# Recurrence split into two column halves, with rebuilt projection schedule, PSUM layout and startup loads

A Trainium2 kernel in raw Bass, reviewed for correctness before it was run.

## The reference

~~~python
import numpy as np
import jax
import jax.numpy as jnp
def _softmax(x, axis=-1):
    return jax.nn.softmax(x, axis=axis)
def _gelu(x):
    return jax.nn.gelu(x, approximate=True)
def _silu(x):
    return jax.nn.silu(x)
def _sigmoid(x):
    return jax.nn.sigmoid(x)
def _layernorm(x, axis=-1, eps=1e-05):
    m = jnp.mean(x, axis=axis, keepdims=True)
    v = jnp.var(x, axis=axis, keepdims=True)
    return (x - m) / jnp.sqrt(v + eps)
def _scatter_add(tgt, idx, src, axis=0):
    return tgt.at[idx].add(src)
def _segment_sum(src, seg, n):
    return jax.ops.segment_sum(src, seg, n)
kernel_name = 'mk_cond_resid_d2_seqx_r2_10ffca'
def setup_inputs(seed: int=0):
    np.random.seed(seed)
    _w = jnp.asarray
    def _rec_inputs():
        import jax
        import jax.numpy as jnp
        _rk = jax.random.key(seed)
        x = -7.109e-05 + 0.9999 * jax.random.normal(jax.random.fold_in(_rk, 1), (8, 1024, 512), jnp.float32)
        _lenS = 1024 - jax.random.randint(jax.random.fold_in(_rk, 7), (8,), 0, max(1, 1024 // 4) + 1, jnp.int32)
        _lenS2 = 1024 - jax.random.randint(jax.random.fold_in(_rk, 8), (8,), 0, max(1, 1024 // 4) + 1, jnp.int32)
        cond_1024 = -0.00356592 + 0.997978 * jax.random.normal(jax.random.fold_in(_rk, 11), (8, 512), jnp.float32)
        return (x, cond_1024)
    x, cond_1024 = _rec_inputs()
    def _L0_cond_setup():
        import jax, jax.numpy as jnp
        import numpy as np
        import math
        N, T, D, H = (128, 256, 512, 512)
        key = jax.random.key(seed)
        k1, k2, k3, k4 = jax.random.split(key, 4)
        x = jax.random.normal(k1, (N, T, D), dtype=jnp.float32)
        h0 = jax.random.normal(k2, (N, H), dtype=jnp.float32)
        Wx = jax.random.normal(k3, (D, H), dtype=jnp.float32) / math.sqrt(D)
        Wh = jax.random.normal(k4, (H, H), dtype=jnp.float32) / math.sqrt(H)
        b = jnp.zeros((H,), dtype=jnp.float32)
        return {'x': x, 'h0': h0, 'Wx': Wx, 'Wh': Wh, 'b': b}
    _L0_cond_all = _L0_cond_setup()
    _L0_cond_in = {k: v for k, v in _L0_cond_all.items() if k in ('Wx', 'Wh', 'b')}
    del _L0_cond_all
    def _L1_cond_setup():
        import jax, jax.numpy as jnp
        import numpy as np
        N, T, D, H = (128, 256, 512, 512)
        key = jax.random.key(seed)
        k1, k2, k3, k4 = jax.random.split(key, 4)
        x = jax.random.normal(k1, (N, T, D), dtype=jnp.float32)
        h0 = jax.random.normal(k2, (N, H), dtype=jnp.float32)
        Wx = jax.random.normal(k3, (D, H), dtype=jnp.float32) / np.sqrt(D)
        Wh = jax.random.normal(k4, (H, H), dtype=jnp.float32) / np.sqrt(H)
        b = jnp.zeros((H,), dtype=jnp.float32)
        return {'x': x, 'h0': h0, 'Wx': Wx, 'Wh': Wh, 'b': b}
    _L1_cond_all = _L1_cond_setup()
    _L1_cond_in = {k: v for k, v in _L1_cond_all.items() if k in ('Wx', 'Wh', 'b')}
    del _L1_cond_all
    return {'x': x, 'cond_1024': cond_1024, 'L0_cond_Wx': _L0_cond_in['Wx'], 'L0_cond_Wh': _L0_cond_in['Wh'], 'L0_cond_b': _L0_cond_in['b'], 'L1_cond_Wx': _L1_cond_in['Wx'], 'L1_cond_Wh': _L1_cond_in['Wh'], 'L1_cond_b': _L1_cond_in['b']}
def reference(x, cond_1024, L0_cond_Wx, L0_cond_Wh, L0_cond_b, L1_cond_Wx, L1_cond_Wh, L1_cond_b):
    import jax
    import jax.numpy as jnp
    def _L0_cond_ref(x, h0, Wx, Wh, b):
        import jax, jax.numpy as jnp
        import numpy as np
        import math
        N, T, D, H = (128, 256, 512, 512)
        xW = jnp.einsum('ntd,dh->nth', x, Wx) + b
        def step(h_prev, xw_t):
            h_next = jnp.tanh(h_prev @ Wh + xw_t)
            return (h_next, h_next)
        _, hs = jax.lax.scan(step, h0, jnp.swapaxes(xW, 0, 1))
        return jnp.swapaxes(hs, 0, 1)
    def _L1_cond_ref(x, h0, Wx, Wh, b):
        import jax, jax.numpy as jnp
        import numpy as np
        N, T, D, H = (128, 256, 512, 512)
        xW = jnp.einsum('ntd,dh->tnh', x, Wx) + b
        def step(h, xw_t):
            h_next = jnp.tanh(h @ Wh + xw_t)
            return (h_next, h_next)
        _, hs = jax.lax.scan(step, h0, xW)
        return jnp.swapaxes(hs, 0, 1)
    x = x + _L0_cond_ref(x, cond_1024, L0_cond_Wx, L0_cond_Wh, L0_cond_b)
    x = x + _L1_cond_ref(x, cond_1024, L1_cond_Wx, L1_cond_Wh, L1_cond_b)
    return x
_drawn_inputs = setup_inputs
def setup_inputs(seed=0):
    import zlib
    import numpy as np
    out = dict(_drawn_inputs(seed))
    spreads = {'L0_cond_b': (0.0, 0.1), 'L1_cond_b': (0.0, 0.1)}
    factors = {}
    for name, (base, spread) in spreads.items():
        noise = np.random.default_rng([zlib.crc32(name.encode()), seed]).standard_normal(out[name].shape)
        drawn = base * np.exp(spread * noise) if base else spread * noise
        out[name] = jnp.asarray(drawn.astype(out[name].dtype))
    for name, factor in factors.items():
        out[name] = (out[name] * factor).astype(out[name].dtype)
    return out
~~~

## The kernel before

This version passed the check below.

~~~python
from contextlib import ExitStack
import numpy as np
import concourse.bass as bass
from concourse import mybir
F32 = mybir.dt.float32
BF16 = mybir.dt.bfloat16
ALU = mybir.AluOpType
ACT = mybir.ActivationFunctionType
AX = mybir.AxisListType
P = 128
B, T, D = 8, 1024, 512
KC = D // P
TC = 32
NCH = T // TC
COLS = KC * B
PARTS = 3
RING = 8
GROUP = 4
DMA = 16
PROJ_STEPS = 6
BEHIND = TC + PROJ_STEPS + 2
FIRST_DUAL = 2
END = NCH + 2
TURN = 2
TURNS = (NCH - FIRST_DUAL) // TURN - 1
AFTER = FIRST_DUAL + TURN * TURNS
BLOCKS = KC * KC
PROJ = [[(1, n) for n in range(BLOCKS) if 1 + n * PROJ_STEPS // BLOCKS == s]
        + [(0, n) for n in range(BLOCKS) if 1 + PROJ_STEPS + n * (TC - 3 - PROJ_STEPS) // BLOCKS == s]
        for s in range(TC)]
class Edge:
    def __init__(self, sem, taken):
        self.sem, self.taken, self.base = sem, taken, 0
    def wait(self, eng, n):
        if n > self.base:
            eng.wait_ge(self.sem, n - self.base)
    def settle(self, eng, slot):
        n = max(self.taken(slot), 0)
        if n > self.base:
            eng.sem_inc(self.sem, self.base - n)
        self.base = n
    def jump(self, slot):
        self.base = self.taken(slot)
def stretches(eng, slot, edges):
    def settle(at):
        for e in edges:
            e.settle(eng, at)
    for i in range(FIRST_DUAL):
        slot(i)
    settle(FIRST_DUAL)
    with eng.Fori(0, TURNS, 1):
        for i in range(FIRST_DUAL, FIRST_DUAL + TURN):
            slot(i)
        settle(FIRST_DUAL + TURN)
    for e in edges:
        e.jump(AFTER)
    for i in range(AFTER, END):
        slot(i)
def build(nc, x, h_init, weights, out):
    ctx = ExitStack()
    with ctx:
        def sb(name, shape, dt=F32):
            return ctx.enter_context(nc.sbuf_tensor(name, shape, dt))
        def sem(name):
            return ctx.enter_context(nc.semaphore(name))
        def upper(ap):
            return ap.bitcast(BF16).rearrange("p (n two) -> p n two", two=2)[:, :, 1]
        LAYERS = (0, 1)
        wx = [sb(f"wx{l}", [P, KC, D]) for l in LAYERS]
        wh = [sb(f"wh{l}", [P, KC * D]) for l in LAYERS]
        wh_rest = [sb(f"wh_rest{l}", [P, KC * D]) for l in LAYERS]
        wh_part = [sb(f"wh_part{l}", [P, PARTS, KC, D], BF16) for l in LAYERS]
        bias = [sb(f"bias{l}", [P, KC]) for l in LAYERS]
        h = [sb(f"h{l}", [P, RING, PARTS, COLS]) for l in LAYERS]
        z = [sb(f"z{l}", [P, COLS]) for l in LAYERS]
        x_in = [sb(f"x_in{i}", [P, TC, COLS]) for i in range(2)]
        x_mid = [sb(f"x_mid{i}", [P, TC, COLS]) for i in range(2)]
        x_out = [sb(f"x_out{i}", [P, TC, COLS]) for i in range(2)]
        xw = [[sb(f"xw{l}_{i}", [P, TC, COLS]) for i in range(2)] for l in LAYERS]
        ps_rec = [[ctx.enter_context(nc.psum_tensor(f"ps_rec{l}_{i}", [P, 512], F32))
                   for i in range(2)] for l in LAYERS]
        ps_proj = [ctx.enter_context(nc.psum_tensor(f"ps_proj{m}", [P, 512], F32)) for m in range(KC)]
        s_wx = [sem(f"wx_loaded{l}") for l in LAYERS]
        s_wh = [sem(f"wh_loaded{l}") for l in LAYERS]
        s_split = [sem(f"wh_split{l}") for l in LAYERS]
        s_small = sem("small_loaded")
        s_placed = sem("first_xw_placed")
        def steps(l):
            return lambda s: TC * s - BEHIND * l
        def edges(name, taken):
            return [Edge(sem(f"{name}{l}"), taken(l)) for l in LAYERS]
        rec_done = edges("rec_done", steps)
        z_done = edges("z_done", steps)
        h_done = edges("h_done", steps)
        split_done = edges("split_done", steps)
        rest_done = edges("rest_done", steps)
        proj_done = edges("proj_done", lambda l: lambda s: KC * (s + 1 - 2 * l))
        xw_done = edges("xw_done", lambda l: lambda s: KC * (s + 1 - 2 * l))
        x_loaded = [Edge(sem(f"x_loaded{j}"), lambda s, j=j: DMA * (s // 2 + 1 - j)) for j in range(2)]
        mid_done = Edge(sem("mid_done"), lambda s: s - 1)
        mid_seen = Edge(sem("mid_seen"), None)
        out_done = Edge(sem("out_done"), None)
        out_free = [Edge(sem(f"out_free{j}"), lambda s, j=j: DMA * (s // 2 - j)) for j in range(2)]
        block = ctx.enter_context(nc.Block())
        def number(l, i, t):
            n = TC * i + t - BEHIND * l
            return n if 0 <= n < T else None
        def projected(l, i):
            c = i + 1 - 2 * l
            return c if 0 <= c < NCH else None
        @block.sync
        def _(sp):
            sp.dma_start(x_in[0][:, :, :], x[:, 0:TC, :]).then_inc(x_loaded[0].sem, DMA)
            sp.dma_start(wx[0][:, :, :], weights[0][0].rearrange("(k p) n -> p k n", p=P)).then_inc(s_wx[0], DMA)
            sp.dma_start(bias[0][:, :], weights[0][2]).then_inc(s_small, DMA)
            sp.dma_start(bias[1][:, :], weights[1][2]).then_inc(s_small, DMA)
            for l in LAYERS:
                sp.dma_start(h[l][:, RING - 1, 0, :], h_init).then_inc(s_small, DMA)
            sp.dma_start(x_in[1][:, :, :], x[:, TC:2 * TC, :]).then_inc(x_loaded[1].sem, DMA)
            sp.dma_start(wx[1][:, :, :], weights[1][0].rearrange("(k p) n -> p k n", p=P)).then_inc(s_wx[1], DMA)
            for i in range(1, END):
                if i + 1 < NCH:
                    mid_seen.wait(sp, i)
                    sp.dma_start(x_in[(i + 1) % 2][:, :, :],
                                 x[:, (i + 1) * TC:(i + 2) * TC, :]).then_inc(
                                     x_loaded[(i + 1) % 2].sem, DMA)
                c = i - 2
                if c >= 0:
                    out_done.wait(sp, c + 1)
                    sp.dma_start(out[:, c * TC:(c + 1) * TC, :], x_out[c % 2][:, :, :]).then_inc(
                        out_free[c % 2].sem, DMA)
            for e in out_free:
                sp.wait_ge(e.sem, (1 + NCH // 2) * DMA - e.taken(AFTER))
        @block.tensor
        def _(pe):
            def recur(l, n):
                split_done[l].wait(pe, n + 1)
                bank = ps_rec[l][n % 2][:, 0:PARTS * COLS].rearrange("p (s m b) -> p s m b", s=PARTS, m=KC)
                parts = h[l][:, (n - 1) % RING, :, :].bitcast(BF16).rearrange(
                    "p s (k b two) -> p s k b two", k=KC, two=2)
                for m in range(KC):
                    for k in range(KC):
                        for s in range(PARTS):
                            first = m == 0 and k == 0 and s == 0
                            last = m == KC - 1 and k == KC - 1 and s == PARTS - 1
                            mm = pe.matmul(bank[:, :, m, :], wh_part[l][:, s, k, m * P:(m + 1) * P],
                                           parts[:, :, k, :, 1], start=first, stop=last,
                                           skip_group_check=True)
                mm.then_inc(rec_done[l].sem, 1)
            def project(l, c, n):
                m, k = n // KC, n % KC
                if n == 0:
                    if l == 0:
                        x_loaded[c % 2].wait(pe, DMA * (c // 2 + 1))
                    else:
                        mid_done.wait(pe, c + 1)
                src = (x_mid if l else x_in)[c % 2][:, :, k * B:(k + 1) * B]
                mm = pe.matmul(ps_proj[m][:, 0:TC * B], wx[l][:, k, m * P:(m + 1) * P], src,
                               start=(k == 0), stop=(k == KC - 1))
                if k == KC - 1:
                    mm.then_inc(proj_done[l].sem, 1)
                elif l == 1 and n == 0:
                    mm.then_inc(mid_seen.sem, 1)
            def slot(i):
                for t in range(TC):
                    if (n := number(0, i, t)) is not None:
                        recur(0, n)
                    for l, block in PROJ[t]:
                        if (c := projected(l, i)) is not None:
                            project(l, c, block)
                    if (n := number(1, i, t)) is not None:
                        if n == 0:
                            pe.wait_ge(s_split[1], 1)
                        recur(1, n)
                    if (i, t) == (0, 0):
                        pe.wait_ge(s_wx[1], DMA)
            pe.wait_ge(s_wx[0], DMA)
            for n in range(BLOCKS):
                project(0, 0, n)
            pe.wait_ge(s_split[0], 1)
            pe.wait_ge(s_placed, 1)
            stretches(pe, slot, [*split_done, *x_loaded, mid_done])
        @block.scalar
        def _(act):
            def evacuate(l, c, m):
                proj_done[l].wait(act, KC * c + m + 1)
                act.activation(xw[l][c % 2][:, :, m * B:(m + 1) * B],
                               ps_proj[m][:, 0:TC * B].rearrange("p (t b) -> p t b", b=B),
                               ACT.Identity, bias=bias[l][:, m:m + 1]).then_inc(xw_done[l].sem, 1)
            def place(l, n):
                c = n // TC
                if n % TC == 0:
                    xw_done[l].wait(act, KC * (c + 1))
                return act.activation(ps_rec[l][n % 2][:, PARTS * COLS:(PARTS + 1) * COLS],
                                      xw[l][c % 2][:, n % TC, :], ACT.Copy)
            def tanh(l, n):
                z_done[l].wait(act, n + 1)
                act.activation(h[l][:, n % RING, 0, :], z[l][:, :], ACT.Tanh).then_inc(h_done[l].sem, 1)
            def slot(i):
                for t in range(TC):
                    for l, block in PROJ[t - 1] if t else []:
                        if block % KC == KC - 1 and (c := projected(l, i)) is not None:
                            evacuate(l, c, block // KC)
                    for l in LAYERS:
                        if (n := number(l, i, t + 1)) is not None:
                            place(l, n)
                    for l in LAYERS:
                        if (n := number(l, i, t)) is not None:
                            tanh(l, n)
            for l in LAYERS:
                act.dma_start(wh[l][:, :].rearrange("p (k n) -> p k n", k=KC),
                              weights[l][1].rearrange("(k p) n -> p k n", p=P)).then_inc(s_wh[l], DMA)
            act.wait_ge(s_small, 4 * DMA)
            for m in range(KC):
                evacuate(0, 0, m)
            place(0, 0).then_inc(s_placed, 1)
            stretches(act, slot, [*z_done, *proj_done, *xw_done])
        def split_wh(eng, l, step):
            flat = [wh_part[l][:, s, :, :].rearrange("p k n -> p (k n)") for s in range(PARTS)]
            eng.wait_ge(s_wh[l], DMA)
            eng.tensor_copy(flat[0], upper(wh[l][:, :]))
            eng.tensor_tensor(wh_rest[l][:, :], wh[l][:, :], upper(wh[l][:, :]), ALU.subtract).then_inc(step, 1)
            eng.wait_ge(step, 1)
            eng.tensor_copy(flat[1], upper(wh_rest[l][:, :]))
            eng.tensor_tensor(flat[2], wh_rest[l][:, :], upper(wh_rest[l][:, :]), ALU.subtract).then_inc(s_split[l], 1)
        s_own = [sem(f"wh_rest_done{l}") for l in LAYERS]
        @block.gpsimd
        def _(pool):
            split_wh(pool, 1, s_own[1])
        @block.vector
        def _(dve):
            def split_h(l, r, n):
                full, rest, last = (h[l][:, r, s, :] for s in range(PARTS))
                dve.tensor_tensor(rest, full, upper(full), ALU.subtract).then_inc(rest_done[l].sem, 1)
                rest_done[l].wait(dve, n)
                dve.tensor_tensor(last, rest, upper(rest), ALU.subtract).then_inc(split_done[l].sem, 1)
            def step(l, n):
                rec_done[l].wait(dve, n + 1)
                dve.tensor_reduce(z[l][:, :],
                                  ps_rec[l][n % 2][:, 0:(PARTS + 1) * COLS].rearrange("p (s c) -> p c s", c=COLS),
                                  AX.X, ALU.add).then_inc(z_done[l].sem, 1)
                h_done[l].wait(dve, n + 1)
                split_h(l, n % RING, n + 2)
            def group(n):
                return slice(n % TC + 1 - GROUP, n % TC + 1), slice(n % RING + 1 - GROUP, n % RING + 1)
            def sum_out(n):
                c, (g, r) = n // TC, group(n)
                if n % TC == GROUP - 1:
                    out_free[c % 2].wait(dve, DMA * (c // 2 + 1))
                op = dve.tensor_tensor(x_out[c % 2][:, g, :], x_mid[c % 2][:, g, :], h[1][:, r, 0, :], ALU.add)
                if n % TC == TC - 1:
                    op.then_inc(out_done.sem, 1)
            def sum_mid(n):
                c, (g, r) = n // TC, group(n)
                op = dve.tensor_tensor(x_mid[c % 2][:, g, :], x_in[c % 2][:, g, :], h[0][:, r, 0, :], ALU.add)
                if n % TC == TC - 1:
                    op.then_inc(mid_done.sem, 1)
            def slot(i):
                for t in range(TC):
                    for l in LAYERS:
                        if (n := number(l, i, t)) is not None:
                            step(l, n)
                    if (n := number(0, i, t - 1)) is not None and n % GROUP == GROUP - 1:
                        sum_mid(n)
                    if (n := number(1, i, t)) is not None and n % GROUP == GROUP - 1:
                        sum_out(n)
            for e in out_free:
                dve.sem_inc(e.sem, DMA)
            split_wh(dve, 0, s_own[0])
            dve.wait_ge(s_small, 4 * DMA)
            for l in LAYERS:
                split_h(l, RING - 1, 1)
            stretches(dve, slot, [*rec_done, *h_done, *rest_done, *out_free])
def kernel(x, cond_1024, L0_cond_Wx, L0_cond_Wh, L0_cond_b, L1_cond_Wx, L1_cond_Wh, L1_cond_b):
    import concourse.bacc as bacc
    from concourse.bass_utils import run_bass_kernel_spmd
    def by_feature(a):
        return np.ascontiguousarray(a)
    x, cond = np.asarray(x), np.asarray(cond_1024)
    arrays = {
        "x_t": by_feature(x.reshape(B, T, KC, P).transpose(3, 1, 2, 0).reshape(P, T, COLS)),
        "cond_t": by_feature(cond.reshape(B, KC, P).transpose(2, 1, 0).reshape(P, COLS)),
    }
    for l, (wx, wh, b) in enumerate(((L0_cond_Wx, L0_cond_Wh, L0_cond_b), (L1_cond_Wx, L1_cond_Wh, L1_cond_b))):
        arrays[f"wx{l}_in"] = np.ascontiguousarray(wx)
        arrays[f"wh{l}_in"] = np.ascontiguousarray(wh)
        arrays[f"b{l}_in"] = by_feature(np.asarray(b).reshape(KC, P).T)
    nc = bacc.Bacc("TRN2", target_bir_lowering=False, num_devices=1)
    ap = {n: nc.dram_tensor(n, a.shape, mybir.dt.from_np(a.dtype), kind="ExternalInput").ap()
          for n, a in arrays.items()}
    out = nc.dram_tensor("out_t", (P, T, COLS), F32, kind="ExternalOutput").ap()
    build(nc, ap["x_t"], ap["cond_t"], [(ap[f"wx{l}_in"], ap[f"wh{l}_in"], ap[f"b{l}_in"]) for l in (0, 1)], out)
    r = run_bass_kernel_spmd(nc, [arrays], core_ids=[0])
    got = np.asarray(r.results[0]["out_t"])
    return np.ascontiguousarray(got.reshape(P, T, KC, B).transpose(3, 1, 2, 0).reshape(B, T, D))
~~~

## The change

The change shortens the serial chain of each recurrence step by working in two halves of the hidden state. The sum, tanh and bf16 split run per half, so the tensor engine can start the next step's products on the first half while the second is still being split. Each layer now owns one PSUM bank per output half instead of one bank per step parity, and a new `placed` semaphore tells the tensor engine that the input term is in position. Projections are issued a whole output block at a time, layer 1 trails by 38 steps instead of 40, and the first `wx` load is split by row block so that the initial projection starts earlier.

~~~diff
--- before.py
+++ after.py
@@ -16,19 +16,18 @@
 PARTS = 3
 RING = 8
 GROUP = 4
 DMA = 16
-PROJ_STEPS = 6
-BEHIND = TC + PROJ_STEPS + 2
+HALVES = 2
+HC = KC // HALVES
+HCOLS = COLS // HALVES
+PROJ = {1 + m: (1, m) for m in range(KC)} | {TC - 3 - 6 * (KC - 1 - m): (0, m) for m in range(KC)}
+BEHIND = TC + KC + 2
 FIRST_DUAL = 2
 END = NCH + 2
 TURN = 2
 TURNS = (NCH - FIRST_DUAL) // TURN - 1
 AFTER = FIRST_DUAL + TURN * TURNS
-BLOCKS = KC * KC
-PROJ = [[(1, n) for n in range(BLOCKS) if 1 + n * PROJ_STEPS // BLOCKS == s]
-        + [(0, n) for n in range(BLOCKS) if 1 + PROJ_STEPS + n * (TC - 3 - PROJ_STEPS) // BLOCKS == s]
-        for s in range(TC)]
 class Edge:
     def __init__(self, sem, taken):
         self.sem, self.taken, self.base = sem, taken, 0
     def wait(self, eng, n):
@@ -76,25 +75,27 @@
         x_in = [sb(f"x_in{i}", [P, TC, COLS]) for i in range(2)]
         x_mid = [sb(f"x_mid{i}", [P, TC, COLS]) for i in range(2)]
         x_out = [sb(f"x_out{i}", [P, TC, COLS]) for i in range(2)]
         xw = [[sb(f"xw{l}_{i}", [P, TC, COLS]) for i in range(2)] for l in LAYERS]
-        ps_rec = [[ctx.enter_context(nc.psum_tensor(f"ps_rec{l}_{i}", [P, 512], F32))
-                   for i in range(2)] for l in LAYERS]
+        ps_rec = [ctx.enter_context(nc.psum_tensor(f"ps_rec{l}", [P, HALVES, 512], F32)) for l in LAYERS]
         ps_proj = [ctx.enter_context(nc.psum_tensor(f"ps_proj{m}", [P, 512], F32)) for m in range(KC)]
-        s_wx = [sem(f"wx_loaded{l}") for l in LAYERS]
+        s_wx = [sem(f"wx_loaded{k}") for k in range(KC)]
+        s_wx1 = sem("wx1_loaded")
         s_wh = [sem(f"wh_loaded{l}") for l in LAYERS]
         s_split = [sem(f"wh_split{l}") for l in LAYERS]
         s_small = sem("small_loaded")
-        s_placed = sem("first_xw_placed")
         def steps(l):
             return lambda s: TC * s - BEHIND * l
+        def halves(l):
+            return lambda s: HALVES * steps(l)(s)
         def edges(name, taken):
             return [Edge(sem(f"{name}{l}"), taken(l)) for l in LAYERS]
-        rec_done = edges("rec_done", steps)
-        z_done = edges("z_done", steps)
-        h_done = edges("h_done", steps)
-        split_done = edges("split_done", steps)
-        rest_done = edges("rest_done", steps)
+        rec_done = edges("rec_done", halves)
+        z_done = edges("z_done", halves)
+        h_done = edges("h_done", halves)
+        rest_done = edges("rest_done", halves)
+        split_done = edges("split_done", halves)
+        placed = edges("placed", steps)
         proj_done = edges("proj_done", lambda l: lambda s: KC * (s + 1 - 2 * l))
         xw_done = edges("xw_done", lambda l: lambda s: KC * (s + 1 - 2 * l))
         x_loaded = [Edge(sem(f"x_loaded{j}"), lambda s, j=j: DMA * (s // 2 + 1 - j)) for j in range(2)]
         mid_done = Edge(sem("mid_done"), lambda s: s - 1)
@@ -110,15 +111,19 @@
             return c if 0 <= c < NCH else None
         @block.sync
         def _(sp):
             sp.dma_start(x_in[0][:, :, :], x[:, 0:TC, :]).then_inc(x_loaded[0].sem, DMA)
-            sp.dma_start(wx[0][:, :, :], weights[0][0].rearrange("(k p) n -> p k n", p=P)).then_inc(s_wx[0], DMA)
+            for k in range(KC):
+                sp.dma_start(wx[0][:, k, :], weights[0][0][k * P:(k + 1) * P, :]).then_inc(s_wx[k], DMA)
             sp.dma_start(bias[0][:, :], weights[0][2]).then_inc(s_small, DMA)
             sp.dma_start(bias[1][:, :], weights[1][2]).then_inc(s_small, DMA)
             for l in LAYERS:
                 sp.dma_start(h[l][:, RING - 1, 0, :], h_init).then_inc(s_small, DMA)
+            sp.wait_ge(s_wx[KC - 1], DMA)
             sp.dma_start(x_in[1][:, :, :], x[:, TC:2 * TC, :]).then_inc(x_loaded[1].sem, DMA)
-            sp.dma_start(wx[1][:, :, :], weights[1][0].rearrange("(k p) n -> p k n", p=P)).then_inc(s_wx[1], DMA)
+            sp.dma_start(wh[1][:, :].rearrange("p (k n) -> p k n", k=KC),
+                         weights[1][1].rearrange("(k p) n -> p k n", p=P)).then_inc(s_wh[1], DMA)
+            sp.dma_start(wx[1][:, :, :], weights[1][0].rearrange("(k p) n -> p k n", p=P)).then_inc(s_wx1, DMA)
             for i in range(1, END):
                 if i + 1 < NCH:
                     mid_seen.wait(sp, i)
                     sp.dma_start(x_in[(i + 1) % 2][:, :, :],
@@ -133,54 +138,58 @@
                 sp.wait_ge(e.sem, (1 + NCH // 2) * DMA - e.taken(AFTER))
         @block.tensor
         def _(pe):
             def recur(l, n):
-                split_done[l].wait(pe, n + 1)
-                bank = ps_rec[l][n % 2][:, 0:PARTS * COLS].rearrange("p (s m b) -> p s m b", s=PARTS, m=KC)
+                placed[l].wait(pe, n + 1)
+                bank = ps_rec[l][:, :, 0:PARTS * HCOLS].rearrange("p a (s m b) -> p a s m b", s=PARTS, m=HC)
                 parts = h[l][:, (n - 1) % RING, :, :].bitcast(BF16).rearrange(
                     "p s (k b two) -> p s k b two", k=KC, two=2)
-                for m in range(KC):
-                    for k in range(KC):
-                        for s in range(PARTS):
-                            first = m == 0 and k == 0 and s == 0
-                            last = m == KC - 1 and k == KC - 1 and s == PARTS - 1
-                            mm = pe.matmul(bank[:, :, m, :], wh_part[l][:, s, k, m * P:(m + 1) * P],
-                                           parts[:, :, k, :, 1], start=first, stop=last,
-                                           skip_group_check=True)
-                mm.then_inc(rec_done[l].sem, 1)
-            def project(l, c, n):
-                m, k = n // KC, n % KC
-                if n == 0:
-                    if l == 0:
-                        x_loaded[c % 2].wait(pe, DMA * (c // 2 + 1))
-                    else:
-                        mid_done.wait(pe, c + 1)
+                for kh in range(HALVES):
+                    split_done[l].wait(pe, HALVES * n + kh + 1)
+                    for m in range(KC):
+                        for k in range(HC * kh, HC * kh + HC):
+                            for s in range(PARTS):
+                                first = kh == 0 and m % HC == 0 and k == 0 and s == 0
+                                last = k == KC - 1 and m % HC == HC - 1 and s == PARTS - 1
+                                mm = pe.matmul(bank[:, m // HC, :, m % HC, :],
+                                               wh_part[l][:, s, k, m * P:(m + 1) * P],
+                                               parts[:, :, k, :, 1], start=first, stop=last,
+                                               skip_group_check=True)
+                        if kh == HALVES - 1 and m % HC == HC - 1:
+                            mm.then_inc(rec_done[l].sem, 1)
+            def project(l, c, m, k):
                 src = (x_mid if l else x_in)[c % 2][:, :, k * B:(k + 1) * B]
                 mm = pe.matmul(ps_proj[m][:, 0:TC * B], wx[l][:, k, m * P:(m + 1) * P], src,
                                start=(k == 0), stop=(k == KC - 1))
                 if k == KC - 1:
                     mm.then_inc(proj_done[l].sem, 1)
-                elif l == 1 and n == 0:
+                elif l == 1 and (m, k) == (0, 0):
                     mm.then_inc(mid_seen.sem, 1)
             def slot(i):
                 for t in range(TC):
                     if (n := number(0, i, t)) is not None:
                         recur(0, n)
-                    for l, block in PROJ[t]:
-                        if (c := projected(l, i)) is not None:
-                            project(l, c, block)
+                    if t in PROJ and (c := projected(PROJ[t][0], i)) is not None:
+                        l, m = PROJ[t]
+                        if m == 0 and l == 0:
+                            x_loaded[c % 2].wait(pe, DMA * (c // 2 + 1))
+                        if m == 0 and l == 1:
+                            mid_done.wait(pe, c + 1)
+                        for k in range(KC):
+                            project(l, c, m, k)
                     if (n := number(1, i, t)) is not None:
                         if n == 0:
                             pe.wait_ge(s_split[1], 1)
                         recur(1, n)
                     if (i, t) == (0, 0):
-                        pe.wait_ge(s_wx[1], DMA)
-            pe.wait_ge(s_wx[0], DMA)
-            for n in range(BLOCKS):
-                project(0, 0, n)
+                        pe.wait_ge(s_wx1, DMA)
+            x_loaded[0].wait(pe, DMA)
+            for k in range(KC):
+                pe.wait_ge(s_wx[k], DMA)
+                for m in range(KC):
+                    project(0, 0, m, k)
             pe.wait_ge(s_split[0], 1)
-            pe.wait_ge(s_placed, 1)
-            stretches(pe, slot, [*split_done, *x_loaded, mid_done])
+            stretches(pe, slot, [*split_done, *placed, *x_loaded, mid_done])
         @block.scalar
         def _(act):
             def evacuate(l, c, m):
                 proj_done[l].wait(act, KC * c + m + 1)
@@ -190,31 +199,33 @@
             def place(l, n):
                 c = n // TC
                 if n % TC == 0:
                     xw_done[l].wait(act, KC * (c + 1))
-                return act.activation(ps_rec[l][n % 2][:, PARTS * COLS:(PARTS + 1) * COLS],
-                                      xw[l][c % 2][:, n % TC, :], ACT.Copy)
+                act.activation(ps_rec[l][:, :, PARTS * HCOLS:(PARTS + 1) * HCOLS],
+                               xw[l][c % 2][:, n % TC, :].rearrange("p (a c) -> p a c", a=HALVES),
+                               ACT.Copy).then_inc(placed[l].sem, 1)
             def tanh(l, n):
-                z_done[l].wait(act, n + 1)
-                act.activation(h[l][:, n % RING, 0, :], z[l][:, :], ACT.Tanh).then_inc(h_done[l].sem, 1)
+                for a in range(HALVES):
+                    cols = slice(a * HCOLS, (a + 1) * HCOLS)
+                    z_done[l].wait(act, HALVES * n + a + 1)
+                    act.activation(h[l][:, n % RING, 0, cols], z[l][:, cols], ACT.Tanh).then_inc(h_done[l].sem, 1)
             def slot(i):
                 for t in range(TC):
-                    for l, block in PROJ[t - 1] if t else []:
-                        if block % KC == KC - 1 and (c := projected(l, i)) is not None:
-                            evacuate(l, c, block // KC)
-                    for l in LAYERS:
-                        if (n := number(l, i, t + 1)) is not None:
-                            place(l, n)
+                    if t - 1 in PROJ:
+                        l, m = PROJ[t - 1]
+                        if (c := projected(l, i)) is not None:
+                            evacuate(l, c, m)
                     for l in LAYERS:
                         if (n := number(l, i, t)) is not None:
                             tanh(l, n)
-            for l in LAYERS:
-                act.dma_start(wh[l][:, :].rearrange("p (k n) -> p k n", k=KC),
-                              weights[l][1].rearrange("(k p) n -> p k n", p=P)).then_inc(s_wh[l], DMA)
+                        if (n := number(l, i, t + 1)) is not None:
+                            place(l, n)
+            act.dma_start(wh[0][:, :].rearrange("p (k n) -> p k n", k=KC),
+                          weights[0][1].rearrange("(k p) n -> p k n", p=P)).then_inc(s_wh[0], DMA)
             act.wait_ge(s_small, 4 * DMA)
             for m in range(KC):
                 evacuate(0, 0, m)
-            place(0, 0).then_inc(s_placed, 1)
+            place(0, 0)
             stretches(act, slot, [*z_done, *proj_done, *xw_done])
         def split_wh(eng, l, step):
             flat = [wh_part[l][:, s, :, :].rearrange("p k n -> p (k n)") for s in range(PARTS)]
             eng.wait_ge(s_wh[l], DMA)
@@ -228,20 +239,22 @@
         def _(pool):
             split_wh(pool, 1, s_own[1])
         @block.vector
         def _(dve):
-            def split_h(l, r, n):
-                full, rest, last = (h[l][:, r, s, :] for s in range(PARTS))
+            def split_h(l, r, a, n):
+                full, rest, last = (h[l][:, r, s, a * HCOLS:(a + 1) * HCOLS] for s in range(PARTS))
                 dve.tensor_tensor(rest, full, upper(full), ALU.subtract).then_inc(rest_done[l].sem, 1)
                 rest_done[l].wait(dve, n)
                 dve.tensor_tensor(last, rest, upper(rest), ALU.subtract).then_inc(split_done[l].sem, 1)
             def step(l, n):
-                rec_done[l].wait(dve, n + 1)
-                dve.tensor_reduce(z[l][:, :],
-                                  ps_rec[l][n % 2][:, 0:(PARTS + 1) * COLS].rearrange("p (s c) -> p c s", c=COLS),
-                                  AX.X, ALU.add).then_inc(z_done[l].sem, 1)
-                h_done[l].wait(dve, n + 1)
-                split_h(l, n % RING, n + 2)
+                for a in range(HALVES):
+                    rec_done[l].wait(dve, HALVES * n + a + 1)
+                    dve.tensor_reduce(z[l][:, a * HCOLS:(a + 1) * HCOLS],
+                                      ps_rec[l][:, a, 0:(PARTS + 1) * HCOLS].rearrange("p (s c) -> p c s", c=HCOLS),
+                                      AX.X, ALU.add).then_inc(z_done[l].sem, 1)
+                for a in range(HALVES):
+                    h_done[l].wait(dve, HALVES * n + a + 1)
+                    split_h(l, n % RING, a, HALVES * (n + 1) + a + 1)
             def group(n):
                 return slice(n % TC + 1 - GROUP, n % TC + 1), slice(n % RING + 1 - GROUP, n % RING + 1)
             def sum_out(n):
                 c, (g, r) = n // TC, group(n)
@@ -268,9 +281,10 @@
                 dve.sem_inc(e.sem, DMA)
             split_wh(dve, 0, s_own[0])
             dve.wait_ge(s_small, 4 * DMA)
             for l in LAYERS:
-                split_h(l, RING - 1, 1)
+                for a in range(HALVES):
+                    split_h(l, RING - 1, a, a + 1)
             stretches(dve, slot, [*rec_done, *h_done, *rest_done, *out_free])
 def kernel(x, cond_1024, L0_cond_Wx, L0_cond_Wh, L0_cond_b, L1_cond_Wx, L1_cond_Wh, L1_cond_b):
     import concourse.bacc as bacc
     from concourse.bass_utils import run_bass_kernel_spmd
~~~

## The check

The check is the build for the chip, then a run in the instruction-level simulator with its race detector on. The run must end, and the outputs must be finite and agree with the reference within bounds. The ways it can end:

A. it passes
B. a data race: two accesses to the same memory (SBUF, PSUM or DRAM) that nothing orders, a PSUM bank conflict among them
C. a semaphore race: a wait that different increments can meet, or an increment or clear that is not ordered with a wait and can change what the wait sees
D. deadlock or hang: instructions wait on each other for ever, whether the build finds the cycle, the simulator stops, or the run times out
E. NaN or inf turns up in an output or on the way
F. wrong values: finite, but they differ from the reference by more than the check allows
G. a read of memory that was never written or still holds another tile's data, or an access out of bounds
H. the build refuses the kernel: no space, an operand or instruction that the hardware rules do not allow, or a check of the builder such as low-precision accumulation
I. the chip stops the program with an error

## The review, before the run

**PSUM reuse (highest risk).** `ps_rec[l]` loses its step parity, so step n+1 reuses the banks of step n.
- `place(l, n+1)` follows `tanh(l, n)` on ScalarE. That function waits `z_done` for 2n+1 and then 2n+2, so both reductions of step n have finished, and so have the matmuls before them.
- `recur(l, n+1)` opens with `placed[l].wait(pe, n + 1)`, evaluated at its own n, so no matmul enters a bank before the placement.
- `rec_done` rises after m=1 and m=3 in the second `kh` pass. The reduce of bank 0 therefore overlaps only matmuls into bank 1.
- Space is 2 layers × 2 banks + 4 `ps_proj` = 8 banks.

**Written bits.** `first` holds at m=0 and m=2 with kh=0, k=0, s=0, which is once per bank. The other block of the bank finds its bits clear and overwrites. The Trainium skill's PSUM page says a start clears bits and not data, so columns 48:64 keep the placed term. The old version relied on the same rule.

**Layout.** The matmul column is s·16 + (m%2)·8 + b, and the reduce views (s c) with c=16. Half a maps to columns 16a..16a+15 of `z`, which are k = 2a and 2a+1. The rearranged `xw` source agrees.

**Semaphore counts at the start of slot s.**
- `split_done`: the last wait is 2(32s−1)+2 = 64s, equal to `halves`. Layer 1 gives 64s−76.
- `z_done`, `h_done` and `rec_done` give the same numbers.
- `rest_done` has reached 64s+2 while 64s is taken. The two left over match the two initial splits, and the first wait in the loop is 131−128 = 3 on a value of 2+1.
- `placed`: 32s waited, and 26 for layer 1 at slot 2.
- `proj_done` and `xw_done`: every evacuation falls at t ≤ 30 of its own slot. `place(0, 32s)` at t=31 waits 4(s+1), as `taken` says.
- `mid_done`, `x_loaded` and `out_free` keep their slots. The loop advances 64 steps, a multiple of `RING` and of both buffer parities.

**Projection schedule.** Layer 1 uses t=1..4, evacuated at 2..5. Its first step of a chunk is at t=6 and is placed at t=5, after the last evacuation. Layer 0 uses t=11, 17, 23, 29, evacuated one step later. Each `ps_proj[m]` rewrite comes after a `recur` whose `split_done` follows that bank's evacuation. The initial k-outer projection interleaves groups in four different banks.

**Buffers.**
- `z`: DVE waits both `h_done` halves before the next reduce.
- `x_mid`: written for chunk c at the latest in slot c+1, t=0. PE reads it from t=1 after `mid_done`. It is rewritten from slot c+2, t=4, after the same columns were summed out.
- `x_in`: reloaded only after `mid_seen`.
- `xw`: written and read on ScalarE, with the two chunks in different buffers.
- The h ring: slots are read at least four steps before they are rewritten.
- The last layer-1 step is at slot 33, t=5, inside `END`.

**Progress.** PE, DVE and ScalarE all handle layer 0 before layer 1 in an iteration. Each `place` precedes the `recur` that needs it, by one iteration. The new SP wait on `s_wx[KC - 1]` depends only on a DMA already issued. `s_wh[1]` now rises from SP, and Pool waits on it.

**Numerics.** The same nine products are summed.

**Least trusted.** While PE reads `parts[:, :, k, :, 1]` for kh=0, DVE may still be writing `rest` and `last` of half 1 in the same ring slot. The bytes are disjoint (k=0,1 against columns 16:32), but PE's strided read over s encloses those of `rest`. A detector that compared bounding ranges would object; one that compares the real access patterns would not. Next comes `place`, one ScalarE write across two banks. The skill's SBUF page reports such PSUM writes measured as working, and nothing touches either bank meanwhile.

Chances: A 0.80, B 0.07, C 0.03, D 0.03, E 0.01, F 0.02, G 0.01, H 0.03, I 0.00.
Forecast: A.

## The result

The version passed the check.

## Why

The version passed, and the code gives a reason for each risky place. No run with a part left out is shown, so every slip below is reasoned from the code and not run.

**One pair of banks per layer.** The old kernel alternated banks by `n % 2`, so `place` for step n+1 could run before `tanh` of step n. Because PE waits for the split that follows that `tanh`, `split_done` covered the placement too.

The new kernel has one bank per half, and `place` now comes after `tanh(l, n)`. `tanh` waits `z_done[l].wait(act, HALVES * n + a + 1)` for both halves. Each `z_done` follows its `rec_done`, so all reads and matmuls of step n are over when the term for step n+1 is written.

`split_done` no longer implies the placement. `placed[l].wait(pe, n + 1)` supplies that order. Leaving it out would let PE start in a bank that ScalarE is still writing. Leaving `place` in its old position could overwrite columns 48:64 before the reduction of step n read them, since nothing would order the two.

**Reduce beside matmul.** `if kh == HALVES - 1 and m % HC == HC - 1` raises `rec_done` after m=1 and m=3 of the second pass. All products of this step for bank 0 are finished at the first increment, and the rest of the step's matmuls write bank 1. An increment in the first pass would have released half a sum.

**Start flags.** `first` is true once per bank, at m=0 and m=2 with kh=0, k=0, s=0.
- With the old `m == 0` test, bank 1 would never be started, and on a chip its products would, from the second step on, add to the last step's sums.
- With a start in each `kh`, the second pass would clear the bits and overwrite the first pass's partial sums.

**Half-ready state.** PE enters kh=0 after `split_done` reaches 2n+1. It reads only k=0 and 1, which are columns 0:16. DVE may still be writing columns 16:32 of that ring slot; ScalarE's tanh of that half stands before the placement that PE has already waited for. The bytes are disjoint, and the race detector reported nothing.

**Counts across the loop.** Five semaphores of each layer now rise twice per step, and `halves` doubles what is taken. At slot 2, layer 0 has taken 128 and layer 1 has taken 52. `placed` rises once per step and keeps `steps`, which gives 64 and 26. Using `steps` for a doubled semaphore would leave extra counts after each turn, and later waits would pass early.

**Projection schedule.** Layer 1 projects at t=1..4 and is evacuated at t=2..5. `BEHIND` is 38, so a layer-1 chunk starts at t=6 and is placed at t=5, after the evacuation in the same trip. A `BEHIND` of 37 would move that placement to t=4. It would then wait on `xw_done` for an evacuation that stands later in ScalarE's own program, and ScalarE would never reach it.

**Startup.** PE waits for each `s_wx[k]` before using that row block. The four accumulation groups that are open at once lie in four different banks.

**Not settled.** The pass does not say how the detector compares strided ranges, how close the values came to the bound, or whether the kernel became faster.

## On a chip

A simulator pass leaves timing open, and with it whether the overlap gains speed. The Trainium skill's PSUM page says collisions go by bank and 32-partition quadrant and that accesses to different banks ran clean, which fits the reduce of one half beside matmuls into the other. The chip's rounding and tanh error over 1024 chained steps rest on nothing shown.

## The review in hindsight

The forecast was right. The deciding step was tracing "`place(l, n+1)` follows `tanh(l, n)` on ScalarE" through both `z_done` waits and on to `placed`. That closes the reuse of the single bank pair, which was the largest new hazard. The count of `first` per bank and the wait of 131−128 = 3 closed the next two.

Two places could have been tighter. The review did not say that moving `place` behind `tanh` removed the old cover from `split_done`, which is why `placed` had to be added. It checked that layer 1's placement at t=5 follows the last evacuation but did not say that the margin is zero trips.

Its least trusted place, the strided read by PE beside writes to the other half, was rightly judged disjoint. The doubt was about the detector, and the run reported no race there.

## What to carry to other kernels

When double buffering is removed, list what the old order gave for free and find the wait that replaces it; here moving the placement behind the tanh made a new semaphore necessary. When a step is split into halves, recount every semaphore that now rises twice, including what is taken back at loop boundaries. When an accumulator begun by start flags moves to more banks, check that, in each step, exactly one start flag falls in each bank and quadrant whose groups are open together and that it precedes all other products of the step there. When a schedule is shortened, check the tightest producer and consumer in the program order of the engine that runs both.
